# Causal linear cross-attention followed by top-1 expert routing over token buckets

A Trainium2 kernel in raw Bass, and a series of changes to it. Each change is traced through the code, then its result is given.

The kernel normalises each tile of 128 tokens, projects queries from `x` and keys and values from `ctx`, and computes chunked causal linear attention plus a router that scatters each finished row into its expert's bucket in DRAM. `schedule` runs five stages (`norm`, `project`, `attend`, `merge`, `route`) as a software pipeline: a prologue of six steps, a `Fori` over tile pairs, and a tail. A second pipeline, `slot_schedule`, then loads 128-row slots from the buckets through a ring of eight buffers, normalises and transposes them, multiplies by the slot's expert weights and scatters the sums to `out`. The attention and expert weights are split into `_hi` and `_lo` parts for three-term products. Every engine has its own stream, and explicit semaphores with computed counts order the engines' sharing of SBUF buffers and PSUM banks.

## The inputs

The reference program's inputs, by name, type and shape:

~~~text
x: float32 [128, 128, 256]
ctx_1024: float32 [128, 128, 256]
L0_xattn_Wq: float32 [256, 256]
L0_xattn_bq: float32 [256]
L0_xattn_Wk: float32 [256, 256]
L0_xattn_bk: float32 [256]
L0_xattn_Wv: float32 [256, 256]
L0_xattn_bv: float32 [256]
L0_xattn_Wo: float32 [256, 256]
L0_xattn_bo: float32 [256]
L0_ffn_W1: float32 [256, 128]
L0_ffn_b1: float32 [128]
L0_ffn_W2: float32 [128, 8]
L0_ffn_b2: float32 [8]
L0_ffn_expert_W: float32 [8, 256, 256]
L0_ffn_expert_b: float32 [8, 256]
~~~

## The kernel

This version passes the check below.

~~~python
import concourse.bass as bass
from concourse import mybir
from contextlib import ExitStack
F32 = mybir.dt.float32
F32R = mybir.dt.float32r
BF16 = mybir.dt.bfloat16
U32 = mybir.dt.uint32
I32 = mybir.dt.int32
ALU = mybir.AluOpType
ACT = mybir.ActivationFunctionType
def build(nc, x, ctx, wq, bq, wk, bk, wv, bv, wo, bo, w1, b1, w2, b2, we, be, out):
    TILES, P, D = x.shape
    KC = D // P
    E = we.shape[0]
    FF = w1.shape[1]
    C = 32
    NCH = P // C
    PAIRS = D // C
    HD = C // 2
    EPS = 1e-5
    TOKENS = TILES * P
    CAP = TOKENS + P
    SPARE = E * CAP
    ROW = D + 4
    MEAN, RSTD, TOKEN = D, D + 2, D + 3
    NOBODY = 1 << 20
    SLOTS = TILES + E
    STAGES = 5
    RING = 8
    WEIGHTS = 16 * (4 + E + 3 + 6)
    POOL_MADE = 18
    MADE = KC + 8
    FILL_STEPS = E + 4 + 3 * (E - 1) + 4
    with ExitStack() as stack:
        def sb(name, shape, dt=F32):
            return stack.enter_context(nc.sbuf_tensor(name, shape, dt))
        def bank(name):
            return stack.enter_context(nc.psum_tensor(name, [P, 512], F32))
        def sem(name):
            return stack.enter_context(nc.semaphore(name))
        buckets = nc.dram_tensor("buckets", (SPARE + P, ROW), F32, kind="Internal").ap()
        ident = sb("ident", [P, P])
        tri = sb("tri", [P, P])
        before = sb("before", [P, P], BF16)
        ones = sb("ones", [P, P], BF16)
        chunk_mask = sb("chunk_mask", [P, 2 * PAIRS, C])
        head_sel = sb("head_sel", [P, 2])
        neg_half = sb("neg_half", [P, 1])
        eps_col = sb("eps_col", [P, 1])
        iota8 = sb("iota8", [P, E])
        tokens = sb("tokens", [P, TILES], U32)
        pad_row = sb("pad_row", [P, ROW])
        pad_at = sb("pad_at", [P, E])
        multiples = sb("multiples", [1, TILES])
        slot_no = sb("slot_no", [1, SLOTS])
        zero_u = sb("zero_u", [P, 1], U32)
        bias_qkv = sb("bias_qkv", [P, 3 * D])
        bias_o = sb("bias_o", [P, D])
        bias_1 = sb("bias_1", [FF, 1])
        bias_2 = sb("bias_2", [P, E])
        stage_w = sb("stage_w", [P, KC, E, D])
        wqkv_hi = sb("wqkv_hi", [P, KC, 3 * D], F32R)
        wqkv_lo = sb("wqkv_lo", [P, KC, 3 * D], F32R)
        wo_hi = sb("wo_hi", [P, KC, D], F32R)
        wo_lo = sb("wo_lo", [P, KC, D], F32R)
        we_hi = sb("we_hi", [P, KC, E, D], F32R)
        we_lo = sb("we_lo", [P, KC, E, D], F32R)
        be_hi = sb("be_hi", [1, E, D], F32R)
        be_lo = sb("be_lo", [1, E, D], F32R)
        stage_be = sb("stage_be", [1, E, D])
        ones_row = sb("ones_row", [1, P], F32R)
        stage_small = sb("stage_small", [P, KC, 4 * D])
        w1_sb = sb("w1_sb", [P, KC, FF])
        w2_sb = sb("w2_sb", [FF, E])
        x_in = sb("x_in", [P, 2, D])
        ctx_in = sb("ctx_in", [P, 2, D])
        st1 = sb("st1", [P, 6])
        mv1 = sb("mv1", [P, 2])
        ve1 = sb("ve1", [P, 1])
        rstd1 = sb("rstd1", [P, 1])
        xn = sb("xn", [P, D])
        xc_hi = sb("xc_hi", [P, 2 * D], F32R)
        xc_lo = sb("xc_lo", [P, 2 * D], F32R)
        qk = sb("qk", [P, 2 * D])
        v = sb("v", [P, 2, D])
        qk_exp = sb("qk_exp", [P, 2 * D])
        qk_pos = sb("qk_pos", [P, 2 * D])
        qkp = sb("qkp", [P, 2 * D])
        qkT = sb("qkT", [P, 2, PAIRS, C])
        qsel = sb("qsel", [P, 2, PAIRS, 2, C])
        state = sb("state", [P, PAIRS, C])
        scores = sb("scores", [P, PAIRS, 2, C])
        z = sb("z", [P, D])
        z_ln = sb("z_ln", [P, D])
        z_inv = sb("z_inv", [P, D])
        z_prod = sb("z_prod", [P, D])
        rz = sb("rz", [P, D])
        res0 = sb("res0", [P, PAIRS, C])
        resT = sb("resT", [P, PAIRS, C])
        res = sb("res", [P, D])
        att = sb("att", [P, D])
        attT_hi = sb("attT_hi", [P, D], F32R)
        attT_lo = sb("attT_lo", [P, D], F32R)
        xb = sb("xb", [P, 2, D])
        row = sb("row", [P, 2, ROW])
        st2 = sb("st2", [P, 6])
        ve2 = sb("ve2", [P, 1])
        x2n = sb("x2n", [P, D])
        x2_f = sb("x2_f", [P, D])
        hT = sb("hT", [FF, P])
        logits = sb("logits", [P, E])
        top = sb("top", [P, 8])
        pick = sb("pick", [P, 8], U32)
        onehot = sb("onehot", [P, E], BF16)
        onehots = sb("onehots", [P, E], BF16)
        ranked = sb("ranked", [P, E])
        rank = sb("rank", [P, 1])
        place = sb("place", [P, 2], U32)
        count = sb("count", [P, E])
        pad_place = sb("pad_place", [P, E], U32)
        over = sb("over", [1, TILES])
        fill = sb("fill", [1, E])
        fill_sum = sb("fill_sum", [1, E])
        one_e = sb("one_e", [1, E])
        jump = sb("jump", [1, E])
        step_row = sb("step_row", [1, SLOTS])
        slot_e = sb("slot_e", [1, SLOTS])
        slot_row = sb("slot_row", [1, SLOTS])
        slot_used = sb("slot_used", [1, SLOTS])
        expert_of = sb("expert_of", [1, SLOTS], I32)
        row_of = sb("row_of", [1, SLOTS], I32)
        rows2 = sb("rows2", [P, RING, ROW])
        x3n = sb("x3n", [P, 2, D])
        x3_hi = sb("x3_hi", [P, 2, D], F32R)
        x3_lo = sb("x3_lo", [P, 2, D], F32R)
        sums = sb("sums", [P, RING, D])
        token = sb("token", [P, RING], U32)
        b_xc = bank("b_xc")
        b_qk = bank("b_qk")
        b_v = bank("b_v")
        b_sc = bank("b_sc")
        b_st = bank("b_st")
        b_y = bank("b_y")
        b_z = bank("b_z")
        b_o = bank("b_o")
        s_wld = sem("s_wld")
        s_cst = sem("s_cst")
        s_hi = sem("s_hi")
        s_const = sem("s_const")
        s_x = [sem("s_x0"), sem("s_x1")]
        s_ctx = [sem("s_ctx0"), sem("s_ctx1")]
        s_bucket = [sem("s_bucket0"), sem("s_bucket1")]
        s_pad = sem("s_pad")
        s_spare = sem("s_spare")
        s_st1 = sem("s_st1")
        s_mv1 = sem("s_mv1")
        s_ve1 = sem("s_ve1")
        s_rstd1 = sem("s_rstd1")
        s_xn = sem("s_xn")
        s_xb = sem("s_xb")
        s_t1 = sem("s_t1")
        s_xch = sem("s_xch")
        s_xcl = sem("s_xcl")
        s_qk = sem("s_qk")
        s_v = sem("s_v")
        s_qkb = sem("s_qkb")
        s_vb = sem("s_vb")
        s_exp = sem("s_exp")
        s_qkp = sem("s_qkp")
        s_qkT = sem("s_qkT")
        s_qsel = sem("s_qsel")
        s_states = sem("s_states")
        s_sc = sem("s_sc")
        s_z = sem("s_z")
        s_state = sem("s_state")
        s_scores = sem("s_scores")
        s_zc = sem("s_zc")
        s_zinv = sem("s_zinv")
        s_zprod = sem("s_zprod")
        s_rz = sem("s_rz")
        s_o = sem("s_o")
        s_res0 = sem("s_res0")
        s_resT = sem("s_resT")
        s_res = sem("s_res")
        s_att = sem("s_att")
        s_attT = sem("s_attT")
        s_ath = sem("s_ath")
        s_atl = sem("s_atl")
        s_y = sem("s_y")
        s_x1s = sem("s_x1s")
        s_st2 = sem("s_st2")
        s_mv2 = sem("s_mv2")
        s_ve2 = sem("s_ve2")
        s_rstd2 = sem("s_rstd2")
        s_token = sem("s_token")
        s_x2n = sem("s_x2n")
        s_x2T = sem("s_x2T")
        s_x2f = sem("s_x2f")
        s_hid = sem("s_hid")
        s_hT = sem("s_hT")
        s_lgp = sem("s_lgp")
        s_pick = sem("s_pick")
        s_hot = sem("s_hot")
        s_ranked = sem("s_ranked")
        s_rank = sem("s_rank")
        s_place = sem("s_place")
        s_hots = sem("s_hots")
        s_count = sem("s_count")
        s_fill = sem("s_fill")
        s_rows2 = [sem(f"s_rows2_{r}") for r in range(RING)]
        s_outs = [sem(f"s_outs{r}") for r in range(RING)]
        s_x3n = sem("s_x3n")
        s_x3T = sem("s_x3T")
        s_x3h = sem("s_x3h")
        s_x3l = sem("s_x3l")
        s_prod = sem("s_prod")
        s_sums = sem("s_sums")
        s_tok2 = sem("s_tok2")
        block = stack.enter_context(nc.Block())
        def n(t, per=1, k=0):
            i, d = t
            return 2 * per * i + per * d + k
        def half(t):
            i, d = t
            return i + d // 2
        def slot(t):
            return t[1] % 2
        def schedule(eng, step):
            def one(i, u, live):
                step(*((i, u - k) if live(k) else None for k in range(STAGES)))
            lead = STAGES + STAGES % 2
            for j in range(lead):
                one(j // 2, j % 2, lambda k: j - k >= 0)
            with eng.Fori(lead // 2, TILES // 2, 1) as i:
                for u in range(2):
                    one(i, u, lambda k: True)
            for j in range(TILES, TILES + STAGES - 1):
                one(j // 2, j % 2, lambda k: j - k < TILES)
        def tile_no(t):
            return 2 * t[0] + t[1] if isinstance(t[0], int) else TILES
        def of(dram, t):
            return dram.rearrange("(i u) p n -> i u p n", u=2)[bass.ds(half(t), 1), slot(t), :, :]\
                .rearrange("o p n -> (o p) n")
        def m(t, per=1, k=0):
            i, d = t
            return RING * per * i + per * d + k
        def turn(t):
            i, d = t
            return i + d // RING
        def slot_schedule(eng, step):
            for j in range(RING):
                step(*((0, j - k) if j - k >= 0 else None for k in range(3)))
            with eng.Fori(1, SLOTS // RING, 1) as i:
                for u in range(RING):
                    step(*((i, u - k) for k in range(3)))
            for j in range(SLOTS, SLOTS + 2):
                step(*((j // RING, j % RING - k) if j - k < SLOTS else None for k in range(3)))
        def slot_no_of(t):
            return RING * t[0] + t[1] if isinstance(t[0], int) else SLOTS
        @block.sync
        def _(sp):
            for k, w in enumerate((wq, wk, wv, wo)):
                sp.dma_start(stage_small[:, :, k * D:(k + 1) * D],
                             w.rearrange("(k p) n -> p k n", p=P)).then_inc(s_wld, 16)
            sp.dma_start(w1_sb[:, :, :], w1.rearrange("(k p) n -> p k n", p=P)).then_inc(s_wld, 16)
            sp.dma_start(w2_sb[:, :], w2).then_inc(s_wld, 16)
            for k, b in enumerate((bq, bk, bv)):
                sp.dma_start(bias_qkv[:, k * D:(k + 1) * D],
                             b.rearrange("(o n) -> o n", o=1).to_broadcast((P, D))).then_inc(s_wld, 16)
            sp.dma_start(bias_o[:, :], bo.rearrange("(o n) -> o n", o=1).to_broadcast((P, D))).then_inc(s_wld, 16)
            sp.dma_start(bias_1[:, :], b1.rearrange("(n o) -> n o", o=1)).then_inc(s_wld, 16)
            sp.dma_start(bias_2[:, :], b2.rearrange("(o n) -> o n", o=1).to_broadcast((P, E))).then_inc(s_wld, 16)
            for e in range(E):
                sp.dma_start(stage_w[:, :, e, :], we[e, :, :].rearrange("(k p) n -> p k n", p=P)).then_inc(s_wld, 16)
            sp.dma_start(stage_be[:, :, :], be.rearrange("(o e) n -> o e n", o=1)).then_inc(s_wld, 16)
            sp.wait_ge(s_const, POOL_MADE)
            sp.dma_start(buckets[SPARE:SPARE + P, :], pad_row[:, :]).then_inc(s_spare, 16)
            def step(norm, project, attend, merge, route):
                if norm:
                    if tile_no(norm) >= 2:
                        sp.wait_ge(s_xb, n(norm, k=-1))
                        sp.wait_ge(s_xn, n(norm, k=-1))
                    sp.dma_start(x_in[:, slot(norm), :], of(x, norm)).then_inc(s_x[slot(norm)], 16)
                    if tile_no(norm) >= 2:
                        sp.wait_ge(s_t1, n(norm, k=-1))
                    sp.dma_start(ctx_in[:, slot(norm), :], of(ctx, norm)).then_inc(s_ctx[slot(norm)], 16)
            schedule(sp, step)
            for s in range(2):
                sp.wait_ge(s_bucket[s], 16 * (TILES // 2))
            sp.wait_ge(s_pad, 16 * E)
            sp.wait_ge(s_spare, 16)
            sp.wait_ge(s_fill, FILL_STEPS)
            def slot_step(load, transpose, multiply):
                if load:
                    r = load[1] % RING
                    first_row = sp.value_load(row_of[0:1, bass.ds(m(load), 1)], min_val=0, max_val=SPARE)
                    if slot_no_of(load) >= RING:
                        sp.wait_ge(s_outs[r], 16 * turn(load))
                    sp.dma_start(rows2[:, r, :], buckets[bass.ds(first_row, P), :]).then_inc(s_rows2[r], 16)
            slot_schedule(sp, slot_step)
        @block.gpsimd
        def _(pool):
            pool.memset(ident[:, :], 0.0).then_inc(s_const, 1)
            pool.memset(tri[:, :], 1.0).then_inc(s_const, 1)
            pool.memset(before[:, :], 1.0).then_inc(s_const, 1)
            pool.memset(ones[:, :], 1.0).then_inc(s_const, 1)
            pool.memset(neg_half[:, :], -0.5).then_inc(s_const, 1)
            pool.memset(eps_col[:, :], EPS).then_inc(s_const, 1)
            pool.memset(onehots[:, :], 0.0).then_inc(s_const, 1)
            pool.memset(pad_row[:, :], 0.0).then_inc(s_const, 1)
            pool.memset(zero_u[:, :], 0).then_inc(s_const, 1)
            pool.iota(iota8[:, :], pattern=[[1, E]], base=0, channel_multiplier=0,
                      allow_small_or_imprecise_dtypes=True).then_inc(s_const, 1)
            pool.iota(tokens[:, :], pattern=[[P, TILES]], base=0, channel_multiplier=1).then_inc(s_const, 1)
            pool.iota(pad_at[:, :], pattern=[[CAP, E]], base=0, channel_multiplier=1,
                      allow_small_or_imprecise_dtypes=True).then_inc(s_const, 1)
            pool.iota(multiples[:, :], pattern=[[P, TILES]], base=0, channel_multiplier=0,
                      allow_small_or_imprecise_dtypes=True).then_inc(s_const, 1)
            pool.iota(slot_no[:, :], pattern=[[1, SLOTS]], base=0, channel_multiplier=0,
                      allow_small_or_imprecise_dtypes=True).then_inc(s_const, 1)
            pool.wait_ge(s_const, 14)
            pool.affine_select(out=ident[:, :], in_=ident[:, :], compare_op=ALU.not_equal, fill=1.0,
                               base=0, pattern=[[-1, P]], channel_multiplier=1).then_inc(s_const, 1)
            pool.affine_select(out=tri[:, :], in_=tri[:, :], compare_op=ALU.is_ge, fill=0.0,
                               base=0, pattern=[[1, P]], channel_multiplier=-1).then_inc(s_const, 1)
            pool.affine_select(out=before[:, :], in_=before[:, :], compare_op=ALU.is_gt, fill=0.0,
                               base=0, pattern=[[1, P]], channel_multiplier=-1).then_inc(s_const, 1)
            pool.memset(pad_row[:, TOKEN:TOKEN + 1].bitcast(U32), NOBODY).then_inc(s_const, 1)
            pool.wait_ge(s_wld, WEIGHTS)
            def step(norm, project, attend, merge, route):
                if norm:
                    pool.wait_ge(s_mv1, n(norm, k=1))
                    pool.tensor_tensor(ve1[:, :], mv1[:, 1:2], eps_col[:, :], ALU.add).then_inc(s_ve1, 1)
                    pool.wait_ge(s_ve1, n(norm, k=1))
                    pool.tensor_tensor(rstd1[:, :], ve1[:, :], neg_half[:, :], ALU.pow).then_inc(s_rstd1, 1)
                if merge:
                    pool.wait_ge(s_res, n(merge, k=1))
                    pool.wait_ge(s_rz, n(merge, k=1))
                    pool.tensor_tensor(att[:, :], res[:, :], rz[:, :], ALU.mult).then_inc(s_att, 1)
                if attend:
                    pool.wait_ge(s_zinv, n(attend, k=1))
                    pool.tensor_tensor(z_prod[:, :], z[:, :], z_inv[:, :], ALU.mult).then_inc(s_zprod, 1)
                if project:
                    if tile_no(project) >= 2:
                        pool.wait_ge(s_x1s, n(project, k=-1))
                    pool.wait_ge(s_x[slot(project)], 16 * half(project) + 16)
                    pool.tensor_tensor(xb[:, slot(project), :], x_in[:, slot(project), :], bias_o[:, :],
                                       ALU.add).then_inc(s_xb, 1)
                if merge:
                    pool.wait_ge(s_mv2, n(merge, k=1))
                    pool.tensor_tensor(ve2[:, :], row[:, slot(merge), MEAN + 1:MEAN + 2], eps_col[:, :],
                                       ALU.add).then_inc(s_ve2, 1)
                    pool.wait_ge(s_ve2, n(merge, k=1))
                    pool.tensor_tensor(row[:, slot(merge), RSTD:RSTD + 1], ve2[:, :], neg_half[:, :],
                                       ALU.pow).then_inc(s_rstd2, 1)
                    pool.tensor_copy(row[:, slot(merge), TOKEN:TOKEN + 1].bitcast(U32),
                                     tokens[:, bass.ds(n(merge), 1)]).then_inc(s_token, 1)
                if route:
                    pool.wait_ge(s_place, n(route, k=1))
                    pool.wait_ge(s_token, n(route, k=1))
                    pool.tensor_tensor(onehots[:, :], onehots[:, :], onehot[:, :], ALU.add).then_inc(s_hots, 1)
                    pool.indirect_dma_start(buckets, bass.IndirectOffsetOnAxis(place[:, slot(route):slot(route) + 1], 0),
                                            row[:, slot(route), :], None).then_inc(s_bucket[slot(route)], 16)
            schedule(pool, step)
            pool.wait_ge(s_count, 3)
            for e in range(E):
                pool.indirect_dma_start(buckets, bass.IndirectOffsetOnAxis(pad_place[:, e:e + 1], 0),
                                        pad_row[:, :], None).then_inc(s_pad, 16)
            def slot_step(load, transpose, multiply):
                if multiply:
                    pool.wait_ge(s_sums, m(multiply, k=1))
                    pool.wait_ge(s_tok2, m(multiply, k=1))
                if load:
                    r = load[1] % RING
                    pool.wait_ge(s_rows2[r], 16 * turn(load) + 16)
                    pool.tensor_tensor(token[:, r:r + 1], rows2[:, r, TOKEN:TOKEN + 1].bitcast(U32), zero_u[:, :],
                                       ALU.add).then_inc(s_tok2, 1)
                if multiply:
                    r = multiply[1] % RING
                    pool.indirect_dma_start(out.rearrange("t p n -> (t p) n"),
                                            bass.IndirectOffsetOnAxis(token[:, r:r + 1], 0), sums[:, r, :], None,
                                            bounds_check=TOKENS - 1, oob_is_err=False).then_inc(s_outs[r], 16)
            slot_schedule(pool, slot_step)
            for r in range(RING):
                pool.wait_ge(s_outs[r], 16 * (SLOTS // RING))
        @block.scalar
        def _(act):
            act.preload_act_table_set("natural_log_exp_and_others")
            act.wait_ge(s_wld, WEIGHTS)
            act.activation(wqkv_hi[:, :, :], stage_small[:, :, 0:3 * D], ACT.Copy).then_inc(s_hi, 1)
            act.activation(wo_hi[:, :, :], stage_small[:, :, 3 * D:4 * D], ACT.Copy).then_inc(s_hi, 1)
            act.activation(be_hi[:, :, :], stage_be[:, :, :], ACT.Copy).then_inc(s_hi, 1)
            for k in range(KC):
                act.activation(we_hi[:, k, :, :], stage_w[:, k, :, :], ACT.Copy).then_inc(s_hi, 1)
            act.wait_ge(s_const, POOL_MADE)
            act.activation(ones_row[:, :], tri[0:1, :], ACT.Copy).then_inc(s_hi, 1)
            act.wait_ge(s_cst, MADE)
            def step(norm, project, attend, merge, route):
                if attend:
                    if tile_no(attend) >= 1:
                        act.wait_ge(s_rz, n(attend))
                    act.wait_ge(s_z, n(attend, k=1))
                    act.activation(z[:, :], b_z[:, 0:D], ACT.Copy).then_inc(s_zc, 1)
                    act.activation(z_ln[:, :], b_z[:, 0:D], ACT.Ln).then_inc(s_zc, 1)
                    act.wait_ge(s_zc, n(attend, 2, 2))
                    act.activation(z_inv[:, :], z_ln[:, :], ACT.Exp, scale=-1.0).then_inc(s_zinv, 1)
                if project:
                    act.wait_ge(s_qkb, n(project, k=1))
                    act.activation(qk_exp[:, :], qk[:, :], ACT.Exp).then_inc(s_exp, 1)
                if route:
                    act.wait_ge(s_x2T, n(route, k=1))
                    act.activation(x2_f[:, :], b_z[:, 0:D], ACT.Copy).then_inc(s_x2f, 1)
                if attend:
                    act.wait_ge(s_states, n(attend, k=1))
                    act.activation(state[C:2 * C, :, :], b_st[C:2 * C, 0:D].rearrange("p (a b) -> p a b", b=C),
                                   ACT.Copy).then_inc(s_state, 1)
                    act.activation(state[2 * C:P, :, :], b_st[2 * C:P, 0:D].rearrange("p (a b) -> p a b", b=C),
                                   ACT.Copy).then_inc(s_state, 1)
                if project:
                    act.activation(qk_pos[:, :], qk[:, :], ACT.Relu).then_inc(s_exp, 1)
                if route:
                    act.wait_ge(s_hid, n(route, k=1))
                    act.activation(hT[:, :], b_y[0:FF, 0:P], ACT.Relu, bias=bias_1[:, :]).then_inc(s_hT, 1)
                if norm:
                    act.wait_ge(s_t1, n(norm, k=1))
                    act.activation(xc_hi[:, :], b_xc[:, :], ACT.Copy).then_inc(s_xch, 1)
                if merge:
                    act.wait_ge(s_attT, n(merge, k=1))
                    act.activation(attT_hi[:, :], b_sc[:, 0:D], ACT.Copy).then_inc(s_ath, 1)
                if project:
                    act.wait_ge(s_qkT, n(project, k=1))
                    for h in range(2):
                        act.activation(qsel[:, slot(project), :, h, :], qkT[:, 0, :, :], ACT.Copy,
                                       scale=head_sel[:, h:h + 1]).then_inc(s_qsel, 1)
                if attend:
                    act.wait_ge(s_o, n(attend, k=1))
                    act.activation(res0[:, :, :],
                                   b_o[:, :].rearrange("p (a h b) -> p a h b", h=2, b=C)[:, :, 0, :],
                                   ACT.Copy, scale=head_sel[:, 0:1]).then_inc(s_res0, 1)
            schedule(act, step)
            def slot_step(load, transpose, multiply):
                if transpose:
                    act.wait_ge(s_x3T, m(transpose, k=1))
                    act.activation(x3_hi[:, transpose[1] % 2, :], (b_xc, b_sc)[transpose[1] % 2][:, 0:D],
                                   ACT.Copy).then_inc(s_x3h, 1)
            slot_schedule(act, slot_step)
        @block.vector
        def _(dve):
            dve.memset(head_sel[:, 0:1], 0.0).then_inc(s_cst, 1)
            dve.memset(head_sel[:, 1:2], 1.0).then_inc(s_cst, 1)
            dve.memset(one_e[:, :], 1.0).then_inc(s_cst, 1)
            dve.wait_ge(s_cst, 3)
            for c in range(NCH):
                dve.memset(head_sel[C * c:C * c + HD, 0:1], 1.0)
                last = dve.memset(head_sel[C * c:C * c + HD, 1:2], 0.0)
            last.then_inc(s_cst, 1)
            dve.wait_ge(s_const, POOL_MADE)
            for c in range(NCH):
                for h in range(2 * PAIRS):
                    last = dve.tensor_copy(chunk_mask[C * c:C * c + C, h, :], tri[C * c:C * c + C, C * c:C * c + C])
            last.then_inc(s_cst, 1)
            dve.wait_ge(s_hi, KC + 4)
            dve.tensor_tensor(wqkv_lo[:, :, :], stage_small[:, :, 0:3 * D], wqkv_hi[:, :, :].bitcast(F32),
                              ALU.subtract).then_inc(s_cst, 1)
            dve.tensor_tensor(wo_lo[:, :, :], stage_small[:, :, 3 * D:4 * D], wo_hi[:, :, :].bitcast(F32),
                              ALU.subtract).then_inc(s_cst, 1)
            dve.tensor_tensor(be_lo[:, :, :], stage_be[:, :, :], be_hi[:, :, :].bitcast(F32), ALU.subtract).then_inc(s_cst, 1)
            for k in range(KC):
                dve.tensor_tensor(we_lo[:, k, :, :], stage_w[:, k, :, :], we_hi[:, k, :, :].bitcast(F32),
                                  ALU.subtract).then_inc(s_cst, 1)
            dve.wait_ge(s_cst, MADE)
            def step(norm, project, attend, merge, route):
                if norm:
                    dve.wait_ge(s_x[slot(norm)], 16 * half(norm) + 16)
                    dve.bn_stats(st1[:, :], x_in[:, slot(norm), :]).then_inc(s_st1, 1)
                    dve.wait_ge(s_st1, n(norm, k=1))
                if route:
                    dve.wait_ge(s_rstd2, n(route, k=1))
                    dve.tensor_scalar(x2n[:, :], row[:, slot(route), 0:D], row[:, slot(route), MEAN:MEAN + 1],
                                      row[:, slot(route), RSTD:RSTD + 1], ALU.subtract, ALU.mult).then_inc(s_x2n, 1)
                if norm:
                    dve.bn_aggr(mv1[:, :], st1[:, :]).then_inc(s_mv1, 1)
                if project:
                    dve.wait_ge(s_qk, n(project, k=1))
                    dve.tensor_tensor(qk[:, :], b_qk[:, :], bias_qkv[:, 0:2 * D], ALU.add).then_inc(s_qkb, 1)
                if project:
                    dve.wait_ge(s_v, n(project, k=1))
                    dve.tensor_tensor(v[:, slot(project), :], b_v[:, 0:D], bias_qkv[:, 2 * D:3 * D],
                                      ALU.add).then_inc(s_vb, 1)
                if norm:
                    dve.wait_ge(s_rstd1, n(norm, k=1))
                    if tile_no(norm) >= 1:
                        dve.wait_ge(s_t1, n(norm))
                    dve.tensor_scalar(xn[:, :], x_in[:, slot(norm), :], mv1[:, 0:1], rstd1[:, 0:1],
                                      ALU.subtract, ALU.mult).then_inc(s_xn, 1)
                if attend:
                    dve.wait_ge(s_sc, n(attend, k=1))
                    dve.tensor_tensor(scores[:, :, :, :].rearrange("p a h b -> p (a h b)"), b_sc[:, :],
                                      chunk_mask[:, :, :].rearrange("p a b -> p (a b)"), ALU.mult).then_inc(s_scores, 1)
                if project:
                    dve.wait_ge(s_exp, n(project, 2, 2))
                    dve.scalar_tensor_tensor(qkp[:, :], qk_exp[:, :], 1.0, qk_pos[:, :], ALU.min, ALU.add).then_inc(s_qkp, 1)
                if route:
                    dve.wait_ge(s_lgp, n(route, k=1))
                    dve.tensor_tensor(logits[:, :], b_z[:, 0:E], bias_2[:, :], ALU.add).then_inc(s_pick, 1)
                    dve.wait_ge(s_pick, n(route, 3, 1))
                if merge:
                    dve.wait_ge(s_ath, n(merge, k=1))
                    dve.tensor_tensor(attT_lo[:, :], b_sc[:, 0:D], attT_hi[:, :].bitcast(F32), ALU.subtract).then_inc(s_atl, 1)
                if route:
                    dve.max(top[:, :], logits[:, :]).then_inc(s_pick, 1)
                    dve.wait_ge(s_pick, n(route, 3, 2))
                if project:
                    dve.wait_ge(s_qkp, n(project, k=1))
                    dve.transpose(qkT[:, :, :, :].rearrange("p q a b -> p (q a b)"), qkp[:, :]).then_inc(s_qkT, 1)
                if route:
                    dve.max_index(pick[:, :], top[:, :], logits[:, :]).then_inc(s_pick, 1)
                if norm:
                    dve.wait_ge(s_xch, n(norm, k=1))
                    dve.tensor_tensor(xc_lo[:, :], b_xc[:, :], xc_hi[:, :].bitcast(F32), ALU.subtract).then_inc(s_xcl, 1)
                if route:
                    if tile_no(route) >= 1:
                        dve.wait_ge(s_hots, n(route))
                    dve.wait_ge(s_pick, n(route, 3, 3))
                    dve.tensor_scalar(onehot[:, :], iota8[:, :], pick[:, 0:1], None, ALU.is_equal).then_inc(s_hot, 1)
                if merge:
                    dve.wait_ge(s_y, n(merge, k=1))
                    dve.wait_ge(s_xb, n(merge, k=1))
                    if tile_no(merge) >= 2:
                        dve.wait_ge(s_bucket[slot(merge)], 16 * half(merge))
                    dve.tensor_tensor(row[:, slot(merge), 0:D], b_y[:, 0:D], xb[:, slot(merge), :], ALU.add).then_inc(s_x1s, 1)
                    dve.wait_ge(s_x1s, n(merge, k=1))
                    dve.bn_stats(st2[:, :], row[:, slot(merge), 0:D]).then_inc(s_st2, 1)
                    dve.wait_ge(s_st2, n(merge, k=1))
                if attend:
                    dve.wait_ge(s_res0, n(attend, k=1))
                    dve.scalar_tensor_tensor(resT[:, :, :],
                                             b_o[:, :].rearrange("p (a h b) -> p a h b", h=2, b=C)[:, :, 1, :],
                                             head_sel[:, 1:2], res0[:, :, :], ALU.mult, ALU.add).then_inc(s_resT, 1)
                if merge:
                    dve.bn_aggr(row[:, slot(merge), MEAN:MEAN + 2], st2[:, :]).then_inc(s_mv2, 1)
                if attend:
                    dve.wait_ge(s_zprod, n(attend, k=1))
                    dve.scalar_tensor_tensor(rz[:, :], z_prod[:, :], 2.0, z_inv[:, :], ALU.subtract, ALU.mult,
                                             reverse0=True).then_inc(s_rz, 1)
                    dve.wait_ge(s_resT, n(attend, k=1))
                    dve.transpose(res[:, :], resT[:, :, :].rearrange("p a b -> p (a b)")).then_inc(s_res, 1)
                if route:
                    dve.wait_ge(s_ranked, n(route, k=1))
                    dve.scalar_tensor_tensor(ranked[:, :], b_v[:, D:D + E], 1.0, onehot[:, :], ALU.mult, ALU.mult,
                                             accum_out=rank[:, :]).then_inc(s_rank, 1)
                    dve.wait_ge(s_rank, n(route, k=1))
                    dve.tensor_scalar(place[:, slot(route):slot(route) + 1], pick[:, 0:1], float(CAP), rank[:, 0:1],
                                      ALU.mult, ALU.add).then_inc(s_place, 1)
            schedule(dve, step)
            done = [0]
            def chain(ins):
                done[0] += 1
                ins.then_inc(s_fill, 1)
                dve.wait_ge(s_fill, done[0])
            dve.wait_ge(s_count, 1)
            dve.tensor_copy(count[:, :], b_v[:, 0:E]).then_inc(s_count, 1)
            dve.wait_ge(s_count, 2)
            dve.tensor_tensor(pad_place[:, :], count[:, :], pad_at[:, :], ALU.add).then_inc(s_count, 1)
            for e in range(E):
                chain(dve.tensor_scalar(over[:, :], multiples[:, :], count[0:1, e:e + 1], None, ALU.is_lt, ALU.add,
                                        accum_out=fill[:, e:e + 1]))
            chain(dve.tensor_tensor_scan(fill_sum[:, :], one_e[:, :], fill[:, :], 0.0, ALU.mult, ALU.add))
            chain(dve.tensor_scalar(jump[:, :], fill[:, :], float(-P), float(CAP), ALU.mult, ALU.add))
            chain(dve.tensor_scalar(slot_row[:, :], slot_no[:, :], float(P), None, ALU.mult))
            chain(dve.memset(slot_e[:, :], 0.0))
            for e in range(E - 1):
                chain(dve.tensor_scalar(step_row[:, :], slot_no[:, :], fill_sum[:, e:e + 1], jump[:, e:e + 1],
                                        ALU.is_ge, ALU.mult))
                chain(dve.tensor_tensor(slot_row[:, :], slot_row[:, :], step_row[:, :], ALU.add))
                chain(dve.scalar_tensor_tensor(slot_e[:, :], slot_no[:, :], fill_sum[:, e:e + 1], slot_e[:, :],
                                               ALU.is_ge, ALU.add))
            chain(dve.tensor_scalar(slot_used[:, :], slot_no[:, :], fill_sum[:, E - 1:E], None, ALU.is_lt))
            chain(dve.scalar_tensor_tensor(slot_row[:, :], slot_row[:, :], float(SPARE), slot_used[:, :],
                                           ALU.subtract, ALU.mult))
            chain(dve.tensor_scalar(row_of[:, :], slot_row[:, :], float(SPARE), None, ALU.add))
            chain(dve.tensor_copy(expert_of[:, :], slot_e[:, :]))
            assert done[0] == FILL_STEPS
            def slot_step(load, transpose, multiply):
                if transpose:
                    dve.wait_ge(s_x3h, m(transpose, k=1))
                    dve.tensor_tensor(x3_lo[:, transpose[1] % 2, :], (b_xc, b_sc)[transpose[1] % 2][:, 0:D],
                                      x3_hi[:, transpose[1] % 2, :].bitcast(F32), ALU.subtract).then_inc(s_x3l, 1)
                if load:
                    r = load[1] % RING
                    dve.wait_ge(s_rows2[r], 16 * turn(load) + 16)
                    if slot_no_of(load) >= 2:
                        dve.wait_ge(s_x3T, m(load, k=-1))
                    dve.tensor_scalar(x3n[:, load[1] % 2, :], rows2[:, r, 0:D], rows2[:, r, MEAN:MEAN + 1],
                                      rows2[:, r, RSTD:RSTD + 1], ALU.subtract, ALU.mult).then_inc(s_x3n, 1)
                if multiply:
                    r = multiply[1] % RING
                    dve.wait_ge(s_prod, m(multiply, k=1))
                    if slot_no_of(multiply) >= RING:
                        dve.wait_ge(s_outs[r], 16 * turn(multiply))
                    dve.tensor_tensor(sums[:, r, :], (b_qk, b_v)[multiply[1] % 2][:, 0:D], rows2[:, r, 0:D],
                                      ALU.add).then_inc(s_sums, 1)
            slot_schedule(dve, slot_step)
        @block.tensor
        def _(pe):
            pe.wait_ge(s_const, POOL_MADE)
            pe.wait_ge(s_cst, MADE)
            pe.wait_ge(s_wld, WEIGHTS)
            def split_product(dst, lhs_hi, lhs_lo, rhs_hi, rhs_lo, last_of_group=True):
                parts = [(k, a, b) for k in range(KC) for a, b in
                         ((lhs_hi, rhs_hi), (lhs_hi, rhs_lo), (lhs_lo, rhs_hi))]
                for i, (k, a, b) in enumerate(parts):
                    last = pe.matmul(dst, a(k), b(k), start=(i == 0), stop=(last_of_group and i == len(parts) - 1))
                return last
            def rows(c):
                return slice(C * c, C * c + C)
            def step(norm, project, attend, merge, route):
                a = slot(attend) if attend else 0
                def score(pairs):
                    for p in pairs:
                        for c in range(NCH):
                            last = pe.matmul(b_sc[rows(c), 2 * C * p:2 * C * (p + 1)], qkT[rows(c), 1, p, :],
                                             qsel[rows(c), a, p, :, :], start=True, stop=True)
                    return last
                def attention(pairs):
                    for p in pairs:
                        for c in range(NCH):
                            last = pe.matmul(b_o[rows(c), 2 * C * p:2 * C * (p + 1)], v[rows(c), a, C * p:C * p + C],
                                             scores[rows(c), p, :, :], start=True, stop=(c == 0))
                        for c in range(1, NCH):
                            last = pe.matmul(b_o[rows(c), 2 * C * p:2 * C * (p + 1)], state[rows(c), p, :],
                                             qsel[rows(c), a, p, :, :], start=False, stop=True)
                    return last
                def project_to(dst, of_ctx, first):
                    at = D * of_ctx
                    return split_product(dst, lambda k: xc_hi[:, at + k * P:at + (k + 1) * P],
                                         lambda k: xc_lo[:, at + k * P:at + (k + 1) * P],
                                         lambda k: wqkv_hi[:, k, first:first + D], lambda k: wqkv_lo[:, k, first:first + D])
                if attend:
                    pe.wait_ge(s_qkp, n(attend, k=1))
                    if tile_no(attend) >= 3:
                        pe.wait_ge(s_pick, n(attend, 3, -8))
                    pe.matmul(b_z[:, 0:D], tri[:, :], qkp[:, 0:D], start=True, stop=True).then_inc(s_z, 1)
                if attend:
                    pe.wait_ge(s_qkT, n(attend, k=1))
                    pe.wait_ge(s_qsel, n(attend, 2, 2))
                if project:
                    pe.wait_ge(s_xcl, n(project, k=1))
                    if tile_no(project) >= 1:
                        pe.wait_ge(s_qkb, n(project))
                    project_to(b_qk[:, 0:D], 0, 0)
                if attend:
                    score(range(0, PAIRS // 2))
                if project:
                    project_to(b_qk[:, D:2 * D], 1, D).then_inc(s_qk, 1)
                if project:
                    if tile_no(project) >= 4:
                        pe.wait_ge(s_rank, n(project, k=-3))
                    project_to(b_v[:, 0:D], 1, 2 * D).then_inc(s_v, 1)
                if attend:
                    pe.wait_ge(s_vb, n(attend, k=1))
                    for p in range(PAIRS):
                        for c in range(NCH - 1, 0, -1):
                            last = pe.matmul(b_st[rows(c), C * p:C * p + C], qkp[0:C * c, D + C * p:D + C * p + C],
                                             v[0:C * c, a, C * p:C * p + C], start=True, stop=True)
                    last.then_inc(s_states, 1)
                if route:
                    pe.wait_ge(s_x2n, n(route, k=1))
                    if attend:
                        pe.wait_ge(s_zc, n(attend, 2, 2))
                    for k in range(KC):
                        last = pe.transpose(b_z[:, k * P:(k + 1) * P], x2n[:, k * P:(k + 1) * P], ident[:, :])
                    last.then_inc(s_x2T, 1)
                if attend:
                    score(range(PAIRS // 2, PAIRS)).then_inc(s_sc, 1)
                if route:
                    pe.wait_ge(s_x2f, n(route, k=1))
                    for k in range(KC):
                        last = pe.matmul(b_y[0:FF, 0:P], w1_sb[:, k, :], x2_f[:, k * P:(k + 1) * P],
                                         start=(k == 0), stop=(k == KC - 1))
                    last.then_inc(s_hid, 1)
                if norm:
                    pe.wait_ge(s_xn, n(norm, k=1))
                    pe.wait_ge(s_ctx[slot(norm)], 16 * half(norm) + 16)
                    for k in range(KC):
                        pe.transpose(b_xc[:, k * P:(k + 1) * P], xn[:, k * P:(k + 1) * P], ident[:, :])
                    for k in range(KC):
                        last = pe.transpose(b_xc[:, D + k * P:D + (k + 1) * P],
                                            ctx_in[:, slot(norm), k * P:(k + 1) * P], ident[:, :])
                    last.then_inc(s_t1, 1)
                if attend:
                    pe.wait_ge(s_state, n(attend, 2, 2))
                    if tile_no(attend) >= 1:
                        pe.wait_ge(s_resT, n(attend))
                    pe.wait_ge(s_scores, n(attend, k=1))
                if merge:
                    pe.wait_ge(s_att, n(merge, k=1))
                    for k in range(KC):
                        last = pe.transpose(b_sc[:, k * P:(k + 1) * P], att[:, k * P:(k + 1) * P], ident[:, :])
                    last.then_inc(s_attT, 1)
                if route:
                    pe.wait_ge(s_hT, n(route, k=1))
                    pe.matmul(b_z[:, 0:E], hT[:, :], w2_sb[:, :], start=True, stop=True).then_inc(s_lgp, 1)
                if attend:
                    attention(range(0, PAIRS // 2))
                if merge:
                    pe.wait_ge(s_atl, n(merge, k=1))
                    split_product(b_y[:, 0:D],
                                  lambda k: attT_hi[:, k * P:(k + 1) * P], lambda k: attT_lo[:, k * P:(k + 1) * P],
                                  lambda k: wo_hi[:, k, :], lambda k: wo_lo[:, k, :]).then_inc(s_y, 1)
                if attend:
                    attention(range(PAIRS // 2, PAIRS)).then_inc(s_o, 1)
                if route:
                    pe.wait_ge(s_hot, n(route, k=1))
                    if project:
                        pe.wait_ge(s_vb, n(project, k=1))
                    if tile_no(route) >= 1:
                        pe.wait_ge(s_hots, n(route))
                    pe.matmul(b_v[:, D:D + E], before[:, :], onehot[:, :], start=True, stop=False)
                    pe.matmul(b_v[:, D:D + E], ones[:, :], onehots[:, :], start=False, stop=True).then_inc(s_ranked, 1)
            schedule(pe, step)
            pe.wait_ge(s_hots, TILES)
            pe.wait_ge(s_rank, TILES)
            pe.matmul(b_v[:, 0:E], ones[:, :], onehots[:, :], start=True, stop=True).then_inc(s_count, 1)
            pe.wait_ge(s_fill, FILL_STEPS)
            def slot_step(load, transpose, multiply):
                if transpose:
                    h = transpose[1] % 2
                    pe.wait_ge(s_x3n, m(transpose, k=1))
                    if slot_no_of(transpose) >= 2:
                        pe.wait_ge(s_x3l, m(transpose, k=-1))
                    for k in range(KC):
                        last = pe.transpose((b_xc, b_sc)[h][:, k * P:(k + 1) * P], x3n[:, h, k * P:(k + 1) * P], ident[:, :])
                    last.then_inc(s_x3T, 1)
                if multiply:
                    h = multiply[1] % 2
                    e = pe.value_load(expert_of[0:1, bass.ds(m(multiply), 1)], min_val=0, max_val=E - 1)
                    pe.wait_ge(s_x3l, m(multiply, k=1))
                    if slot_no_of(multiply) >= 2:
                        pe.wait_ge(s_sums, m(multiply, k=-1))
                    dst = (b_qk, b_v)[h][:, 0:D]
                    split_product(dst,
                                  lambda k: x3_hi[:, h, k * P:(k + 1) * P], lambda k: x3_lo[:, h, k * P:(k + 1) * P],
                                  lambda k: we_hi[:, k, bass.ds(e, 1), :], lambda k: we_lo[:, k, bass.ds(e, 1), :],
                                  last_of_group=False)
                    pe.matmul(dst, ones_row[:, :], be_hi[0:1, bass.ds(e, 1), :], start=False, stop=False)
                    pe.matmul(dst, ones_row[:, :], be_lo[0:1, bass.ds(e, 1), :], start=False, stop=True)\
                        .then_inc(s_prod, 1)
            slot_schedule(pe, slot_step)
_INS = ["x", "ctx_1024", "L0_xattn_Wq", "L0_xattn_bq", "L0_xattn_Wk", "L0_xattn_bk", "L0_xattn_Wv",
        "L0_xattn_bv", "L0_xattn_Wo", "L0_xattn_bo", "L0_ffn_W1", "L0_ffn_b1", "L0_ffn_W2", "L0_ffn_b2",
        "L0_ffn_expert_W", "L0_ffn_expert_b"]
def kernel(**inputs):
    import numpy as np
    import concourse.bacc as bacc
    from concourse.bass_utils import run_bass_kernel_spmd
    nc = bacc.Bacc("TRN2", target_bir_lowering=False, num_devices=1)
    arrays, args = {}, []
    for name in _INS:
        a = np.ascontiguousarray(inputs[name])
        arrays[f"in_{name}"] = a
        args.append(nc.dram_tensor(f"in_{name}", a.shape, mybir.dt.from_np(a.dtype), kind="ExternalInput").ap())
    out = nc.dram_tensor("out", arrays["in_x"].shape, F32, kind="ExternalOutput").ap()
    build(nc, *args, out)
    return run_bass_kernel_spmd(nc, [arrays], core_ids=[0]).results[0]["out"]
~~~

## The check

Each version is built for the chip and then run in the instruction-level simulator with its race detector on. The run must end, and the outputs must be finite and agree with the reference within bounds. A version can fail by a data race (a PSUM bank conflict among them), a semaphore race, a deadlock, NaN or inf, wrong values, a read of memory that it has not written, or a refusal by the build. The simulator fills memory that was never written with NaN and refuses most reads of bytes that still belong to an earlier tile.

## Change 1, to the kernel above

This one passes the check and is taken as given; a later change starts from it.

~~~diff
--- before.py
+++ after.py
@@ -144,6 +144,9 @@
         b_z = bank("b_z")
         b_o = bank("b_o")
         s_wld = sem("s_wld")
+        s_eld = sem("s_eld")
+        s_ehi = sem("s_ehi")
+        s_elo = sem("s_elo")
         s_cst = sem("s_cst")
         s_hi = sem("s_hi")
         s_const = sem("s_const")
@@ -247,12 +250,15 @@
         def turn(t):
             i, d = t
             return i + d // RING
-        def slot_schedule(eng, step):
+        def slot_schedule(eng, step, begin=lambda first, how_many: None):
+            begin((0, -2), RING)
             for j in range(RING):
                 step(*((0, j - k) if j - k >= 0 else None for k in range(3)))
             with eng.Fori(1, SLOTS // RING, 1) as i:
+                begin((i, -2), RING)
                 for u in range(RING):
                     step(*((i, u - k) for k in range(3)))
+            begin((SLOTS // RING, -2), 2)
             for j in range(SLOTS, SLOTS + 2):
                 step(*((j // RING, j % RING - k) if j - k < SLOTS else None for k in range(3)))
         def slot_no_of(t):
~~~

## Change 2, on top of change 1

~~~diff
--- before.py
+++ after.py
@@ -27,9 +27,10 @@
     SLOTS = TILES + E
     STAGES = 5
     RING = 8
-    WEIGHTS = 16 * (4 + E + 3 + 6)
+    WEIGHTS = 16 * 12
+    EXPERTS = 16 * (E + 1)
     POOL_MADE = 18
-    MADE = KC + 8
+    MADE = 7
     FILL_STEPS = E + 4 + 3 * (E - 1) + 4
     with ExitStack() as stack:
         def sb(name, shape, dt=F32):
@@ -251,7 +252,7 @@
             i, d = t
             return i + d // RING
         def slot_schedule(eng, step, begin=lambda first, how_many: None):
-            begin((0, -2), RING)
+            begin((0, 0), RING - 2)
             for j in range(RING):
                 step(*((0, j - k) if j - k >= 0 else None for k in range(3)))
             with eng.Fori(1, SLOTS // RING, 1) as i:
@@ -276,11 +277,12 @@
             sp.dma_start(bias_o[:, :], bo.rearrange("(o n) -> o n", o=1).to_broadcast((P, D))).then_inc(s_wld, 16)
             sp.dma_start(bias_1[:, :], b1.rearrange("(n o) -> n o", o=1)).then_inc(s_wld, 16)
             sp.dma_start(bias_2[:, :], b2.rearrange("(o n) -> o n", o=1).to_broadcast((P, E))).then_inc(s_wld, 16)
-            for e in range(E):
-                sp.dma_start(stage_w[:, :, e, :], we[e, :, :].rearrange("(k p) n -> p k n", p=P)).then_inc(s_wld, 16)
-            sp.dma_start(stage_be[:, :, :], be.rearrange("(o e) n -> o e n", o=1)).then_inc(s_wld, 16)
-            sp.wait_ge(s_const, POOL_MADE)
-            sp.dma_start(buckets[SPARE:SPARE + P, :], pad_row[:, :]).then_inc(s_spare, 16)
+            def load_experts():
+                for e in range(E):
+                    sp.dma_start(stage_w[:, :, e, :], we[e, :, :].rearrange("(k p) n -> p k n", p=P)).then_inc(s_eld, 16)
+                sp.dma_start(stage_be[:, :, :], be.rearrange("(o e) n -> o e n", o=1)).then_inc(s_eld, 16)
+                sp.wait_ge(s_const, POOL_MADE)
+                sp.dma_start(buckets[SPARE:SPARE + P, :], pad_row[:, :]).then_inc(s_spare, 16)
             def step(norm, project, attend, merge, route):
                 if norm:
                     if tile_no(norm) >= 2:
@@ -290,6 +292,8 @@
                     if tile_no(norm) >= 2:
                         sp.wait_ge(s_t1, n(norm, k=-1))
                     sp.dma_start(ctx_in[:, slot(norm), :], of(ctx, norm)).then_inc(s_ctx[slot(norm)], 16)
+                    if tile_no(norm) == 1:
+                        load_experts()
             schedule(sp, step)
             for s in range(2):
                 sp.wait_ge(s_bucket[s], 16 * (TILES // 2))
@@ -395,9 +399,6 @@
             act.wait_ge(s_wld, WEIGHTS)
             act.activation(wqkv_hi[:, :, :], stage_small[:, :, 0:3 * D], ACT.Copy).then_inc(s_hi, 1)
             act.activation(wo_hi[:, :, :], stage_small[:, :, 3 * D:4 * D], ACT.Copy).then_inc(s_hi, 1)
-            act.activation(be_hi[:, :, :], stage_be[:, :, :], ACT.Copy).then_inc(s_hi, 1)
-            for k in range(KC):
-                act.activation(we_hi[:, k, :, :], stage_w[:, k, :, :], ACT.Copy).then_inc(s_hi, 1)
             act.wait_ge(s_const, POOL_MADE)
             act.activation(ones_row[:, :], tri[0:1, :], ACT.Copy).then_inc(s_hi, 1)
             act.wait_ge(s_cst, MADE)
@@ -430,6 +431,12 @@
                 if norm:
                     act.wait_ge(s_t1, n(norm, k=1))
                     act.activation(xc_hi[:, :], b_xc[:, :], ACT.Copy).then_inc(s_xch, 1)
+                if norm and tile_no(norm) == 2:
+                    act.wait_ge(s_eld, EXPERTS)
+                    act.activation(be_hi[:, :, :], stage_be[:, :, :], ACT.Copy).then_inc(s_ehi, 1)
+                if norm and 2 <= tile_no(norm) < 2 + KC:
+                    piece = tile_no(norm) - 2
+                    act.activation(we_hi[:, piece, :, :], stage_w[:, piece, :, :], ACT.Copy).then_inc(s_ehi, 1)
                 if merge:
                     act.wait_ge(s_attT, n(merge, k=1))
                     act.activation(attT_hi[:, :], b_sc[:, 0:D], ACT.Copy).then_inc(s_ath, 1)
@@ -465,15 +472,11 @@
                 for h in range(2 * PAIRS):
                     last = dve.tensor_copy(chunk_mask[C * c:C * c + C, h, :], tri[C * c:C * c + C, C * c:C * c + C])
             last.then_inc(s_cst, 1)
-            dve.wait_ge(s_hi, KC + 4)
+            dve.wait_ge(s_hi, 3)
             dve.tensor_tensor(wqkv_lo[:, :, :], stage_small[:, :, 0:3 * D], wqkv_hi[:, :, :].bitcast(F32),
                               ALU.subtract).then_inc(s_cst, 1)
             dve.tensor_tensor(wo_lo[:, :, :], stage_small[:, :, 3 * D:4 * D], wo_hi[:, :, :].bitcast(F32),
                               ALU.subtract).then_inc(s_cst, 1)
-            dve.tensor_tensor(be_lo[:, :, :], stage_be[:, :, :], be_hi[:, :, :].bitcast(F32), ALU.subtract).then_inc(s_cst, 1)
-            for k in range(KC):
-                dve.tensor_tensor(we_lo[:, k, :, :], stage_w[:, k, :, :], we_hi[:, k, :, :].bitcast(F32),
-                                  ALU.subtract).then_inc(s_cst, 1)
             dve.wait_ge(s_cst, MADE)
             def step(norm, project, attend, merge, route):
                 if norm:
@@ -529,6 +532,15 @@
                         dve.wait_ge(s_hots, n(route))
                     dve.wait_ge(s_pick, n(route, 3, 3))
                     dve.tensor_scalar(onehot[:, :], iota8[:, :], pick[:, 0:1], None, ALU.is_equal).then_inc(s_hot, 1)
+                if norm and tile_no(norm) == 3:
+                    dve.wait_ge(s_ehi, 1)
+                    dve.tensor_tensor(be_lo[:, :, :], stage_be[:, :, :], be_hi[:, :, :].bitcast(F32),
+                                      ALU.subtract).then_inc(s_elo, 1)
+                if norm and 3 <= tile_no(norm) < 3 + KC:
+                    piece = tile_no(norm) - 3
+                    dve.wait_ge(s_ehi, 2 + piece)
+                    dve.tensor_tensor(we_lo[:, piece, :, :], stage_w[:, piece, :, :], we_hi[:, piece, :, :].bitcast(F32),
+                                      ALU.subtract).then_inc(s_elo, 1)
                 if merge:
                     dve.wait_ge(s_y, n(merge, k=1))
                     dve.wait_ge(s_xb, n(merge, k=1))
@@ -729,6 +741,11 @@
             pe.wait_ge(s_rank, TILES)
             pe.matmul(b_v[:, 0:E], ones[:, :], onehots[:, :], start=True, stop=True).then_inc(s_count, 1)
             pe.wait_ge(s_fill, FILL_STEPS)
+            pe.wait_ge(s_elo, 1 + KC)
+            experts = []
+            def load_experts(first, how_many):
+                for k in range(how_many):
+                    experts.append(pe.value_load(expert_of[0:1, bass.ds(m(first, k=k), 1)], min_val=0, max_val=E - 1))
             def slot_step(load, transpose, multiply):
                 if transpose:
                     h = transpose[1] % 2
~~~

The change moves the expert weights' loading and hi/lo splitting from the preamble into early tile steps under `s_eld`, `s_ehi` and `s_elo`, and defines an expert-number reader on the tensor engine. Two things are to be checked: whether `WEIGHTS`, `MADE` and the `s_hi` wait equal the increments that remain, and whether each `tile_no(norm)` condition emits its piece exactly once, after the data it reads.

The sync engine issues 4 + 2 + 3 + 3 = 12 transfers on `s_wld`, and `WEIGHTS` is 192. The vector engine increments `s_cst` 3 + 1 + 1 + 2 = 7 times, which is `MADE`. `wqkv_hi`, `wo_hi` and `ones_row` give `s_hi` its 3. All three counts match.

`tile_no(norm)` runs 0 to 5 in the prologue, is `TILES` (six or more) in the `Fori`, and `norm` is `None` in the tail, so each condition fires in the prologue alone. `b_qk` has 512 columns for `2 * D`, so `KC` is 2. The sync engine's `load_experts` runs at tile 1 and adds 16 * (E + 1) to `s_eld`; its `s_const` wait needs only Pool's opening instructions.

The scalar engine waits `EXPERTS` at tile 2, copies `be_hi` and piece 0, then piece 1 at tile 3: `s_ehi` reaches 3. The vector engine waits 1 and 2 at tile 3, and 3 at tile 4. Its `s_xch` wait in the same step already lies behind those copies in the scalar queue, so no circle forms. `s_elo` reaches 3, the tensor engine's `1 + KC`.

Verdict: it passes the check.

Result: the version passed the check.

## Change 3, on top of change 2

~~~diff
--- before.py
+++ after.py
@@ -757,7 +757,7 @@
                     last.then_inc(s_x3T, 1)
                 if multiply:
                     h = multiply[1] % 2
-                    e = pe.value_load(expert_of[0:1, bass.ds(m(multiply), 1)], min_val=0, max_val=E - 1)
+                    e = experts.pop(0)
                     pe.wait_ge(s_x3l, m(multiply, k=1))
                     if slot_no_of(multiply) >= 2:
                         pe.wait_ge(s_sums, m(multiply, k=-1))
@@ -769,7 +769,7 @@
                     pe.matmul(dst, ones_row[:, :], be_hi[0:1, bass.ds(e, 1), :], start=False, stop=False)
                     pe.matmul(dst, ones_row[:, :], be_lo[0:1, bass.ds(e, 1), :], start=False, stop=True)\
                         .then_inc(s_prod, 1)
-            slot_schedule(pe, slot_step)
+            slot_schedule(pe, slot_step, load_experts)
 _INS = ["x", "ctx_1024", "L0_xattn_Wq", "L0_xattn_bq", "L0_xattn_Wk", "L0_xattn_bk", "L0_xattn_Wv",
         "L0_xattn_bv", "L0_xattn_Wo", "L0_xattn_bo", "L0_ffn_W1", "L0_ffn_b1", "L0_ffn_W2", "L0_ffn_b2",
         "L0_ffn_expert_W", "L0_ffn_expert_b"]
~~~

The change makes the tensor engine take each slot's expert number from the `experts` list, which `load_experts`, now passed to `slot_schedule`, fills in batches. Two things are to be checked: whether each `experts.pop(0)` yields the value loaded for the slot being multiplied, across prologue, `Fori` and tail, and whether the registers of a whole batch stay valid until their matmuls use them.

`begin((0, 0), RING - 2)` appends slots 0 to 5. The prologue multiplies `(0, j - 2)` from `j = 2` to 7, so it pops slots 0 to 5 and empties the list. In the `Fori`, `begin((i, -2), RING)` appends slots 8i-2 to 8i+5, and the steps multiply `(i, u - 2)` for `u` 0 to 7: the same eight in the same order. The tail appends `SLOTS` - 2 and `SLOTS` - 1, and its two steps multiply exactly those. Every pop yields its own slot's number.

All loads follow `pe.wait_ge(s_fill, FILL_STEPS)`; the last `chain` instruction writes `expert_of`, and nothing writes it afterwards. The list never holds more than eight values, each from its own `value_load`, with registers allocated by `bacc.Bacc`.

The loop body is traced once, so each trip reloads its eight values at its head, behind the previous trip's matmuls in one stream. The Trainium skill's page "TensorE: Matmul & The Clock Gate" says operand addresses are extracted at decode, so a reload cannot redirect an earlier matmul.

Verdict: it passes the check.

Result: the version passed the check.

## Change 4, on top of change 2

~~~diff
--- before.py
+++ after.py
@@ -399,6 +399,9 @@
             act.wait_ge(s_wld, WEIGHTS)
             act.activation(wqkv_hi[:, :, :], stage_small[:, :, 0:3 * D], ACT.Copy).then_inc(s_hi, 1)
             act.activation(wo_hi[:, :, :], stage_small[:, :, 3 * D:4 * D], ACT.Copy).then_inc(s_hi, 1)
+            act.activation(be_hi[:, :, :], stage_be[:, :, :], ACT.Copy).then_inc(s_hi, 1)
+            for k in range(KC):
+                act.activation(we_hi[:, k, :, :], stage_w[:, k, :, :], ACT.Copy).then_inc(s_hi, 1)
             act.wait_ge(s_const, POOL_MADE)
             act.activation(ones_row[:, :], tri[0:1, :], ACT.Copy).then_inc(s_hi, 1)
             act.wait_ge(s_cst, MADE)
@@ -757,7 +760,7 @@
                     last.then_inc(s_x3T, 1)
                 if multiply:
                     h = multiply[1] % 2
-                    e = pe.value_load(expert_of[0:1, bass.ds(m(multiply), 1)], min_val=0, max_val=E - 1)
+                    e = experts.pop(0)
                     pe.wait_ge(s_x3l, m(multiply, k=1))
                     if slot_no_of(multiply) >= 2:
                         pe.wait_ge(s_sums, m(multiply, k=-1))
@@ -769,7 +772,7 @@
                     pe.matmul(dst, ones_row[:, :], be_hi[0:1, bass.ds(e, 1), :], start=False, stop=False)
                     pe.matmul(dst, ones_row[:, :], be_lo[0:1, bass.ds(e, 1), :], start=False, stop=True)\
                         .then_inc(s_prod, 1)
-            slot_schedule(pe, slot_step)
+            slot_schedule(pe, slot_step, load_experts)
 _INS = ["x", "ctx_1024", "L0_xattn_Wq", "L0_xattn_bq", "L0_xattn_Wk", "L0_xattn_bk", "L0_xattn_Wv",
         "L0_xattn_bv", "L0_xattn_Wo", "L0_xattn_bo", "L0_ffn_W1", "L0_ffn_b1", "L0_ffn_W2", "L0_ffn_b2",
         "L0_ffn_expert_W", "L0_ffn_expert_b"]
~~~

The change puts copies into `be_hi` and `we_hi` in the scalar engine's preamble and makes the tensor engine take expert numbers from the `experts` list that `load_experts` fills. Two things are to be checked: whether each `experts.pop(0)` yields the number of the slot being multiplied, and whether `stage_be` and `stage_w` have been loaded before every scalar-engine copy that reads them.

`begin((0, 0), RING - 2)` appends slots 0 to 5, which the prologue pops at `j` 2 to 7. Each `Fori` trip appends 8i-2 to 8i+5 and multiplies `(i, u - 2)` over eight steps; the tail appends and multiplies `SLOTS` - 2 and `SLOTS` - 1. Each `experts.pop(0)` gets its slot's number, so this place holds.

The scalar preamble waits `act.wait_ge(s_wld, WEIGHTS)`, that is 192, reached by twelve transfers. None of them writes `stage_be` or `stage_w`. Those are filled by the sync engine's `load_experts` at `tile_no(norm) == 1`: after the twelve come four `x_in` and `ctx_in` loads, E loads of `stage_w`, and `stage_be` last. They count on `s_eld`, whose only wait is at tile 2, behind the new copies. The `be_hi` copy, released by `s_wld` alone, reads `stage_be` before its transfer has landed.

The `we_hi` copies have the same fault but queue behind it. Secondly, `dve.wait_ge(s_hi, 3)` is now met without `ones_row`; its third increment comes from the `be_hi` copy itself, so the unwritten read is met first.

Verdict: it reads memory that it has not written, or goes out of bounds.

Result: the version read memory that it had not written, or went out of bounds.

~~~text
RuntimeError: Attempt to read data for sbuf tensor stage_be (id: 34) accessed memory that's uninitialized
~~~
